# A change to a kernel

A Trainium2 kernel in raw Bass. Each change is traced through the code before it is run; then its result is given, and at the end why.

## The inputs

From the reference program:

~~~python
kernel_name = 'mk_macaron_d1_jaxref_r4_4761e6'
_drawn_inputs = setup_inputs
def setup_inputs(seed: int=0):
    np.random.seed(seed)
    _w = jnp.asarray
    def _L0_attn_setup():
        import jax, jax.numpy as jnp
        import numpy as np
        H = 256
        B_SZ = 4
        L = 512
        key = jax.random.key(seed)
        ks = jax.random.split(key, 7)
        s_in = 1.0 / np.sqrt(H)
        x = jax.random.normal(ks[0], (B_SZ, L, H), dtype=jnp.float32)
        W_proj = jax.random.uniform(ks[1], (4 * H, H), minval=-s_in, maxval=s_in, dtype=jnp.float32)
        W_delta = jax.random.uniform(ks[2], (H, H), minval=-s_in, maxval=s_in, dtype=jnp.float32)
        b_delta = jax.random.uniform(ks[3], (H,), minval=-s_in, maxval=s_in, dtype=jnp.float32)
        A = 0.02 * jax.random.normal(ks[4], (1, 1, H), dtype=jnp.float32)
        Bp = 0.02 * jax.random.normal(ks[5], (1, H, 1), dtype=jnp.float32)
        D = jnp.ones((1,), dtype=jnp.float32)
        return {'x': x, 'W_proj': W_proj, 'A': A, 'Bp': Bp, 'D': D, 'W_delta': W_delta, 'b_delta': b_delta}
    _L0_attn_in = _L0_attn_setup()
    def _L0_ffn_setup():
        import math
        import jax, jax.numpy as jnp
        import numpy as np
        CAPACITY_FACTOR = 1.25
        key = jax.random.key(seed)
        ks = jax.random.split(key, 5)
        B, S, H, F, E = (4, 1024, 256, 256, 32)
        scale_in = 1.0 / math.sqrt(H)
        scale_mid = 1.0 / math.sqrt(F)
        return {'x': jax.random.normal(ks[0], (B, S, H), dtype=jnp.float32), 'w_router': jax.random.normal(ks[1], (H, E), dtype=jnp.float32) * scale_in, 'w_gate': jax.random.normal(ks[2], (E, H, F), dtype=jnp.float32) * scale_in, 'w_up': jax.random.normal(ks[3], (E, H, F), dtype=jnp.float32) * scale_in, 'w_down': jax.random.normal(ks[4], (E, F, H), dtype=jnp.float32) * scale_mid}
    _L0_ffn_in = _L0_ffn_setup()
    _d = {'L0_attn_x': _L0_attn_in['x'], 'L0_attn_W_proj': _L0_attn_in['W_proj'], 'L0_attn_A': _L0_attn_in['A'], 'L0_attn_Bp': _L0_attn_in['Bp'], 'L0_attn_D': _L0_attn_in['D'], 'L0_attn_W_delta': _L0_attn_in['W_delta'], 'L0_attn_b_delta': _L0_attn_in['b_delta'], 'L0_ffn_w_router': _L0_ffn_in['w_router'], 'L0_ffn_w_gate': _L0_ffn_in['w_gate'], 'L0_ffn_w_up': _L0_ffn_in['w_up'], 'L0_ffn_w_down': _L0_ffn_in['w_down']}
    _x0 = _d['L0_attn_x']
    _d['L0_attn_x'] = jax.random.normal(jax.random.fold_in(jax.random.key(seed), 1), (8, 2048, 256), dtype=_x0.dtype)
    del _x0
    return _d
def setup_inputs(seed=0):
    import zlib
    import numpy as np
    out = dict(_drawn_inputs(seed))
    spreads = {}
    factors = {}
    for name, (base, spread) in spreads.items():
        noise = np.random.default_rng([zlib.crc32(name.encode()), seed]).standard_normal(out[name].shape)
        drawn = base * np.exp(spread * noise) if base else spread * noise
        out[name] = jnp.asarray(drawn.astype(out[name].dtype))
    for name, factor in factors.items():
        out[name] = (out[name] * factor).astype(out[name].dtype)
    return out
~~~

## The kernel

This version passes the check below. Parts that the changes do not touch are left out, as marked.

~~~python
from contextlib import ExitStack
import concourse.bass as bass
from concourse import mybir
ALU = mybir.AluOpType
ACT = mybir.ActivationFunctionType
AX = mybir.AxisListType.X
F32 = mybir.dt.float32
F32R = mybir.dt.float32r
BF16 = mybir.dt.bfloat16
U32 = mybir.dt.uint32
P = 128
H = 256
# ... lines 13 to 15 left out
BATCH, SEQ = 8, 2048
T = BATCH * SEQ
NT = T // P
TB = SEQ // P
# ... lines 20 to 22 left out
CH = 2
NC = TB // CH
NU = BATCH * NC
CT = CH * P
EPS = 1e-5
# ... lines 28 to 32 left out
XR = 3
NQ4 = NT // 4
PASSED = {}
def apart(eng):
    eng.sem_inc(PASSED[eng.engine], 1)
class Count:
    def __init__(self, sem, credit=0):
        self.sem, self.credit = sem, credit
    def at(self, n):
        assert n + self.credit >= 1
        return n + self.credit
    def grant(self, eng):
        eng.sem_inc(self.sem, self.credit)
class Links:
    def __init__(self, sem):
        self.sem, self.n = sem, 0
# ... lines 49 to 51 left out
def macaron(nc, x, w_proj0, w_delta_t, w_c, w_c_t, w_r_t, a_vec, b_vec, d_vec, b_delta,
            w_router, w_gate, w_up, w_down, c_f32, c_bf16, c_u32, out):
    with ExitStack() as ctx:
# ... lines 55 to 61 left out
        def count(name, credit=0):
            return Count(sem(name), credit)
        for eng in (nc.vector, nc.scalar, nc.gpsimd):
            PASSED[eng.engine] = sem("passed")
        x1_rows = nc.dram_tensor("x1_rows", [T, H], F32, kind="Internal").ap()
# ... lines 67 to 70 left out
        CF = sb([P, NF], name="cf")
# ... lines 72 to 82 left out
        REV = CF[:, 128:160]
        NHALF = CF[:, 160:168]
        PLACE = CF[:, 168:168 + ET]
        TRI = CB[:, 0:128]
        ONES = CB[:, 128:256]
        def mid(ap, n):
            return ap.unsqueeze(1).to_broadcast([P, n, ap.shape[1]])
        def last(ap, k):
            return ap.unsqueeze(2).to_broadcast([P, ap.shape[1], k])
        class Stream:
            X = sb([P, XR, TB, H], F32, name="x")
            SLOTS = 4 * XR
            loaded = [sem(f"x_in{k}") for k in range(4 * XR)]
            stored = [sem(f"x_out{k}") for k in range(4 * XR)]
            def __init__(self, turn, src, dst):
                self.first = turn * NQ4
                self.src = src.rearrange("(q j p) d -> q p j d", p=P, j=4)
                self.dst = dst.rearrange("(q j p) d -> q p j d", p=P, j=4)
            def pair(self, n):
                b = (n + 2 * self.first) // NC % XR
                return self.X[:, b, CH * n % TB:CH * n % TB + CH, :]
            def tile(self, k):
                return self.X[:, (k + 4 * self.first) // TB % XR, k % TB, :]
            def quarter(self, q):
                return self.X[:, (q + self.first) // 4 % XR, 4 * (q % 4):4 * (q % 4) + 4, :]
            def load(self, sp, q):
                use, slot = divmod(q + self.first, self.SLOTS)
                if use:
                    sp.wait_ge(self.stored[slot], 16 * use)
                sp.dma_start(self.quarter(q), self.src[q]).then_inc(self.loaded[slot], 16)
            def arrived(self, eng, q):
                use, slot = divmod(q + self.first, self.SLOTS)
                eng.wait_ge(self.loaded[slot], 16 * (use + 1))
            def store(self, sp, q, based):
                sp.wait_ge(based.sem, based.at(2 * q + 2))
                sp.dma_start(self.dst[q], self.quarter(q)).then_inc(self.stored[(q + self.first) % self.SLOTS], 16)
            def all_stored(self, sp):
                for k in range(self.SLOTS):
                    sp.wait_ge(self.stored[k], 16 * len(range(k, self.first + NQ4, self.SLOTS)))
        class Tail:
            def __init__(self, stack, tag, turn_banks, logit_banks, count_bank, groups, stream, slots):
                self.bt, self.bl, self.bc = turn_banks, logit_banks, count_bank
                self.groups, self.stream, self.slots = groups, stream, slots
                self.group_of = [g for g, (lo, hi) in enumerate(groups) for _ in range(lo, hi)]
                s = lambda shape, dt=F32, name="r": sb(shape, dt, stack, name)
                gt = CH * max(hi - lo for lo, hi in groups)
                self.bs = s([P, 2, gt, 6])
                self.mv = s([P, 2, gt, 2])
                self.rb, self.nb, self.ve, self.mn = (s([P, 2, TB]) for _ in range(4))
                self.s1, self.s2 = s([P, 2, TB]), s([P, 2, TB])
                self.xn = s([P, XR, TB, RW], F32, "xn")
                self.xt = s([P, 2, HC, CH, P])
                self.d = s([P, TB, E])
                self.cand = s([P, TB, E])
                self.oh = s([P, TB, E], BF16)
                self.small = s([P, 9, TB])
                self.slot = s([P, XR, TB], U32)
                self.carry = s([P, E], BF16)
                self.cr = s([P, E])
                self.stats_in = count(f"{tag}_bn")
# ... lines 143 to 148 stand in the diff
                self.evac = count(f"{tag}_evac", 2)
                self.logits = count(f"{tag}_logits", 2)
                self.shifted = count(f"{tag}_shifted", 2)
                self.chosen = count(f"{tag}_chosen")
                self.expd = count(f"{tag}_exp")
                self.ohd = count(f"{tag}_onehot")
                self.cnt = count(f"{tag}_count")
                self.cread = count(f"{tag}_count_read")
                self.carried = count(f"{tag}_carried")
                self.ready = count(f"{tag}_slots", 2)
                self.total = sem(f"{tag}_total")
                self.scattered = [sem(f"{tag}_scattered{k}") for k in range(XR)]
                self.pool_links = Links(sem(f"{tag}_pool"))
                self.post_links = Links(sem(f"{tag}_post"))
            def dve_setup(self, dve):
                self.shifted.grant(dve)
                self.ready.grant(dve)
                dve.memset(self.carry[:], 0.0).then_inc(self.carried.sem, 1)
            def dve_stats(self, dve, n):
                lo = self.groups[self.group_of[n]][0]
                for j in range(CH):
                    ins = dve.bn_stats(self.bs[:, self.group_of[n] % 2, CH * (n - lo) + j, :],
                                       self.stream.tile(CH * n + j))
                ins.then_inc(self.stats_in.sem, 1)
            def dve_aggr(self, dve, g):
                lo, hi = self.groups[g]
                dve.wait_ge(self.rdone.sem, self.rdone.at(g - 1))
                dve.wait_ge(self.stats_in.sem, self.stats_in.at(hi))
                apart(dve)
# ... lines 178 to 183 stand in the diff
                lo, hi = self.groups[g]
                t, r, n = lo // NC, lo // NC % 2, CH * (hi - lo)
                k = slice(CH * lo % TB, CH * lo % TB + n)
                if lo % NC == 0:
                    pool.wait_ge(self.ready.sem, self.ready.at(t - 1))
                    pool.wait_ge(self.normed.sem, self.normed.at(NC * (t - 1)))
                    pool.wait_ge(self.based.sem, self.based.at(NC * (t - 1)))
                pool.wait_ge(self.stats.sem, self.stats.at(g + 1))
                apart(pool)
                links = self.pool_links
                nc.gpsimd.tensor_scalar(self.ve[:, r, k], self.mv[:, g % 2, 0:n, 1], EPS, None, ALU.add)
                nc.gpsimd.tensor_scalar(self.mn[:, r, k], self.mv[:, g % 2, 0:n, 0], -1.0, None,
                                        ALU.mult).then_inc(links.sem, 1)
                pool.wait_ge(links.sem, links.next())
                apart(pool)
                nc.gpsimd.tensor_tensor(self.rb[:, r, k], self.ve[:, r, k], NHALF[:, 0:n],
                                        ALU.pow).then_inc(links.sem, 1)
                pool.wait_ge(links.sem, links.next())
                apart(pool)
                nc.gpsimd.tensor_tensor(self.nb[:, r, k], self.mn[:, r, k], self.rb[:, r, k],
                                        ALU.mult).then_inc(self.rdone.sem, 1)
                nc.gpsimd.tensor_scalar(self.s1[:, r, k], self.rb[:, r, k], 0.5, 1.0, ALU.mult, ALU.add)
                pool.wait_ge(self.rdone.sem, self.rdone.at(g + 1))
# ... lines 207 to 212 stand in the diff
                pool.wait_ge(self.scaled.sem, self.scaled.at(self.group_of[n] + 1))
                apart(pool)
                for j in range(CH):
                    k = CH * n % TB + j
                    x_t = self.stream.tile(CH * n + j)
                    ins = nc.gpsimd.tensor_scalar(x_t, x_t, self.s1[:, t % 2, k:k + 1], self.s2[:, t % 2, k:k + 1],
                                                  ALU.mult, ALU.add)
                ins.then_inc(self.based.sem, 1)
            def pool_scatter(self, pool, t, tiles):
                pool.wait_ge(self.ready.sem, self.ready.at(t + 1))
                apart(pool)
                for k in tiles:
                    nc.gpsimd.indirect_dma_start(
                        out=self.slots, out_offset=bass.IndirectOffsetOnAxis(ap=self.slot[:, t % XR, k:k + 1], axis=0),
                        in_=self.xn[:, t % XR, k, :], in_offset=None, bounds_check=DROP - 1, oob_is_err=False,
                    ).then_inc(self.scattered[t % XR], 16)
            def all_scattered(self, pool):
                for k in range(XR):
                    pool.wait_ge(self.scattered[k], 16 * TB * len(range(k, BATCH, XR)))
            def act_setup(self, act):
                self.evac.grant(act)
                self.normed.grant(act)
            def act_norm(self, act, n):
                t = n // NC
                if n % NC == 0 and t >= XR:
                    act.wait_ge(self.scattered[t % XR], 16 * TB * (t // XR))
                act.wait_ge(self.rdone.sem, self.rdone.at(self.group_of[n] + 1))
                apart(act)
                for j in range(CH):
                    k = CH * n % TB + j
                    ins = act.activation(self.xn[:, t % XR, k, 0:H], self.stream.tile(CH * n + j), ACT.Identity,
                                         bias=self.nb[:, t % 2, k:k + 1], scale=self.rb[:, t % 2, k:k + 1])
                ins.then_inc(self.normed.sem, 1)
            def act_evac(self, act, n):
                act.wait_ge(self.turned.sem, self.turned.at(n + 1))
                act.wait_ge(self.logits.sem, self.logits.at(n - 1))
                act.copy(self.xt[:, n % 2].rearrange("p a b c -> p (a b c)"),
                         ps[:, self.bt[n % len(self.bt)], :]).then_inc(self.evac.sem, 1)
            def act_base(self, act, n):
                t = n // NC
                act.wait_ge(self.normed.sem, self.normed.at(n + 1))
                act.wait_ge(self.scaled.sem, self.scaled.at(self.group_of[n] + 1))
                apart(act)
                for j in range(CH):
                    k = CH * n % TB + j
                    x_t = self.stream.tile(CH * n + j)
                    ins = act.activation(x_t, x_t, ACT.Identity, bias=self.s2[:, t % 2, k:k + 1],
                                         scale=self.s1[:, t % 2, k:k + 1])
                ins.then_inc(self.based.sem, 1)
            def act_exp(self, act, t):
                act.wait_ge(self.chosen.sem, self.chosen.at(t + 1))
                act.activation(self.d[:], self.d[:], ACT.Exp).then_inc(self.expd.sem, 1)
            def pe_setup(self, pe):
                self.logits.grant(pe)
            def pe_turn(self, pe, n):
                pe.wait_ge(self.normed.sem, self.normed.at(n + 1))
                pe.wait_ge(self.evac.sem, self.evac.at(n + 1 - len(self.bt)))
                for j in range(CH):
                    for h in range(HC):
                        o = (h * CH + j) * P
                        ins = pe.transpose(ps[:, self.bt[n % len(self.bt)], o:o + P],
                                           self.xn[:, n // NC % XR, CH * n % TB + j, h * P:(h + 1) * P], IDENT)
                ins.then_inc(self.turned.sem, 1)
            def pe_logits(self, pe, n):
                t = n // NC
                pe.wait_ge(self.evac.sem, self.evac.at(n + 1))
                if n % NC == 0:
                    pe.wait_ge(self.shifted.sem, self.shifted.at(t + 1 - len(self.bl)))
                for j in range(CH):
                    k = CH * n % TB + j
# ... lines 283 to 286 left out
            def pe_count(self, pe, t):
# ... lines 288 to 292 left out
                pe.matmul(ct, ONES, mid(self.carry[:], TB), start=True, stop=False, skip_group_check=True)
                for j in range(TB - 1):
                    pe.matmul(ct[:, j + 1:, :], ONES, mid(self.oh[:, j, :], TB - 1 - j), start=False, stop=False,
# ... lines 296 to 302 left out
            def dve_empty(self, dve):
# ... lines 304 to 308 left out
                dve.tensor_scalar(free, free, float(BIG), None, ALU.mult).then_inc(links.sem, 1)
                dve.wait_ge(links.sem, links.next())
                dve.tensor_copy(EMPTY[:], free)
            def post(self, dve, t, step):
                links, s = self.post_links, self.small
                lg = ps[:, self.bl[t % len(self.bl)], :].rearrange("p (t e) -> p t e", e=E)
                ct = ps[:, self.bc, :].rearrange("p (t e) -> p t e", e=E)
                mx, rr, se, gt, ci, acc, t1, t2, std = (s[:, k, :] for k in range(9))
                row = self.xn[:, t % XR]
                if step == 0:
                    dve.wait_ge(self.logits.sem, self.logits.at(NC * t + NC))
                    dve.reduce_max(mx, lg, AX).then_inc(links.sem, 1)
                    dve.wait_ge(links.sem, links.next())
                    dve.tensor_tensor(self.d[:], lg, last(mx, E), ALU.subtract).then_inc(self.shifted.sem, 1)
                if step == 1:
                    dve.wait_ge(self.shifted.sem, self.shifted.at(t + 1))
                    dve.scalar_tensor_tensor(self.cand[:], self.d[:], 0.0, mid(REV, TB), ALU.is_ge,
                                             ALU.mult).then_inc(self.chosen.sem, 1)
                    dve.wait_ge(self.chosen.sem, self.chosen.at(t + 1))
                    dve.reduce_max(rr, self.cand[:], AX).then_inc(links.sem, 1)
                    dve.wait_ge(links.sem, links.next())
                    dve.tensor_tensor(self.oh[:], mid(REV, TB), last(rr, E), ALU.is_equal).then_inc(self.ohd.sem, 1)
                if step == 2:
                    dve.tensor_tensor(std, self.ve[:, t % 2, :], self.rb[:, t % 2, :], ALU.mult)
                    dve.tensor_scalar(row[:, :, R_B], self.mn[:, t % 2, :], -1.0, None, ALU.mult)
                    dve.tensor_copy(row[:, :, R_ID].bitcast(U32), TOK[:, TB * t:TB * t + TB])
                    dve.wait_ge(self.expd.sem, self.expd.at(t + 1))
                    dve.reduce_sum(se, self.d[:], AX).then_inc(links.sem, 1)
                    dve.wait_ge(links.sem, links.next())
                    dve.tensor_scalar(row[:, :, R_A], std, 0.5, None, ALU.add)
                    dve.reciprocal(gt, se).then_inc(links.sem, 1)
                    dve.wait_ge(links.sem, links.next())
                if step == 3:
                    dve.wait_ge(self.cnt.sem, self.cnt.at(t + 1))
                    dve.tensor_tensor(self.cand[:], self.oh[:], ct, ALU.mult).then_inc(self.cread.sem, 1)
                    dve.wait_ge(self.cread.sem, self.cread.at(t + 1))
                    dve.reduce_sum(ci, self.cand[:], AX)
                    dve.reduce_sum(self.cr[:], self.oh[:].rearrange("p t e -> p e t"), AX).then_inc(links.sem, 1)
                    dve.wait_ge(links.sem, links.next())
                    dve.tensor_scalar(acc, ci, float(CAP), None, ALU.is_le)
                    dve.scalar_tensor_tensor(t1, rr, float(-CAP), ci, ALU.mult, ALU.add).then_inc(links.sem, 1)
                    dve.tensor_tensor(self.carry[:], self.carry[:], self.cr[:], ALU.add).then_inc(self.carried.sem, 1)
                    dve.wait_ge(links.sem, links.next())
                    dve.scalar_tensor_tensor(t2, t1, float(DROP - 1 - BIG), acc, ALU.add, ALU.mult).then_inc(links.sem, 1)
                    dve.scalar_tensor_tensor(row[:, :, R_G], gt, 0.5, acc, ALU.mult, ALU.mult)
                    dve.wait_ge(links.sem, links.next())
                    dve.tensor_scalar(t1, t2, float(BIG), None, ALU.add).then_inc(links.sem, 1)
                    dve.wait_ge(links.sem, links.next())
                    dve.tensor_copy(self.slot[:, t % XR, :], t1).then_inc(self.ready.sem, 1)
        def fill(sp, k, slots, n):
            rows = slots.rearrange("(n p k) d -> n p (k d)", p=P, k=FR)
            sp.dma_start(rows[n], ZERO[:]).then_inc(filled[k], 16)
        def batches(S, at):
            return [t for t in range(BATCH) if NC * t + at == S]
        def route():
            with ExitStack() as st:
                stream = Stream(0, x, x1_rows)
                groups = []
                for t in range(BATCH):
# ... lines 368 to 374 stand in the diff
                WIN = sb([P, 6, H], F32, st, "win")
                DV = sb([P, 1], F32, st, "dv")
                WT = sb([P, 2, H], F32, st, "wt")
                block = st.enter_context(nc.Block())
                @block.sync
                def _(sp):
                    sp.dma_start(CF[:], c_f32).then_inc(s_const, 16)
                    for q in range(4):
                        stream.load(sp, q)
                    sp.dma_start(CB[:], c_bf16).then_inc(s_const, 16)
                    sp.dma_start(TOK[:], c_u32).then_inc(s_const, 16)
                    sp.dma_start(WR[:], w_router.rearrange("(a p) e -> p a e", p=P)).then_inc(s_const, 16)
                    for k, w in enumerate((w_proj0, w_delta_t, w_r_t)):
                        sp.dma_start(WIN[:, 2 * k:2 * k + 2, :], w.rearrange("(a p) e -> p a e", p=P)).then_inc(s_w, 16)
                    sp.dma_start(DV[:], d_vec.to_broadcast([P, 1])).then_inc(s_w, 16)
                    for q in range(4, 8):
                        stream.load(sp, q)
# ... lines 392 to 399 stand in the diff
                            stream.load(sp, q - 1 + 4 * XR)
# ... lines 401 to 413 stand in the diff
                            for t in batches(S, SCATTER + u):
                                tail.pool_scatter(pool, t, (2 * u, 2 * u + 1))
                    tail.all_scattered(pool)
                @block.scalar
                def _(act):
                    tail.act_setup(act)
                    tail.based.grant(act)
                    for S in range(NU + 12):
                        for t in batches(S, POST + 2):
                            tail.act_exp(act, t)
                        if S < NU:
                            tail.act_norm(act, S)
                        if 0 <= S - 1 < NU:
                            tail.act_evac(act, S - 1)
                        if 0 <= S - BASE < NU:
                            tail.act_base(act, S - BASE)
                @block.vector
# ... lines 431 to 436 stand in the diff
                                tail.post(dve, t, q)
                        for g, (lo, hi) in enumerate(groups):
                            if lo - LEAD == S:
                                for n in range(lo, hi):
# ... lines 441 to 447 stand in the diff
                            dve.tensor_scalar(WIN[:, 4:6, :], WIN[:, 4:6, :], DV[:, 0:1], None,
                                              ALU.mult).then_inc(s_prepd, 1)
                            dve.wait_ge(s_prepd, 2)
                            dve.tensor_copy(WA[:, 0:2, :], WT[:])
                            dve.tensor_copy(WA[:, 4:6, :], WIN[:, 4:6, :]).then_inc(s_prepd, 1)
                            dve.wait_ge(s_prepd, 3)
                            dve.tensor_tensor(WA[:, 2:4, :], WT[:], WA[:, 0:2, :].bitcast(F32),
                                              ALU.subtract).then_inc(s_prepd, 1)
                            dve.tensor_tensor(WA[:, 6:8, :], WIN[:, 4:6, :], WA[:, 4:6, :].bitcast(F32),
                                              ALU.subtract).then_inc(s_prepd, 1)
                    tail.dve_empty(dve)
                @block.tensor
                def _(pe):
                    pe.wait_ge(s_const, 64)
                    tail.pe_setup(pe)
                    for S in range(NU + 12):
                        if S == 4:
                            pe.wait_ge(s_w, 64)
                            for kh in range(HC):
                                for j in range(HC):
                                    ins = pe.matmul(ps[:, 5, kh * H:(kh + 1) * H], WIN[:, j, kh * P:(kh + 1) * P],
                                                    WIN[:, 2 + j, :], start=(j == 0), stop=(j == HC - 1))
                            ins.then_inc(s_prep, 1)
                        for t in batches(S, POST + 2):
                            tail.pe_count(pe, t)
                        if S < NU:
                            tail.pe_turn(pe, S)
                        if 0 <= S - 1 < NU:
                            tail.pe_logits(pe, S - 1)
                    tail.pe_total(pe)
        NQ = (ET + 1) // 2
        GR, YR = 3, 3
        w_in = sem("e_w_in")
        xg_in = [sem(f"e_xg_in{r}") for r in range(GR)]
        y_out = [sem(f"e_y_out{r}") for r in range(YR)]
        whi = count("e_whi")
        wlo = count("e_wlo", 1)
        masked = count("e_id_masked")
        oidx = count("e_oidx")
        based = count("e_base")
        turned = count("e_turned")
        xhi = count("e_xhi")
        xlo = count("e_xlo", 2)
        gu = count("e_gu", 4)
        silu = count("e_silu")
        hm = count("e_h", 2)
        hhi = count("e_hhi")
        hlo = count("e_hlo", 2)
        yd = count("e_y", 2 * NQ)
        ysum = count("e_ysum", 2)
        def experts(turn, slots, rows):
            with ExitStack() as st:
                first, end = turn * E, turn * E + E
                WRAW = sb([P, 6, F], F32, st, "wraw")
                WS = sb([P, 2, 2, 6, F], F32R, st, "ws")
                XG = sb([P, GR, ET, RW], F32, st, "xg")
                XS = sb([P, 2, HC, CAP], F32R, st, "xs")
                SG = sb([P, 2, SL], F32, st, "sg")
                HF = sb([P, 2, SL], F32, st, "hf")
                HS = sb([P, 2, HC, CAP], F32R, st, "hs")
# ... lines 508 to 513 left out
                def _(sp):
                    views = [w.rearrange("e (a p) f -> e p a f", p=P) for w in (w_gate, w_up, w_down)]
                    slot_rows = slots.rearrange("(e k p) d -> e p k d", p=P, k=ET)
                    def weights(e):
                        sp.wait_ge(wlo.sem, wlo.at(3 * e))
                        for k, v in enumerate(views):
                            sp.dma_start(WRAW[:, 2 * k:2 * k + 2, :], v[e % E]).then_inc(w_in, 16)
                    def slots_in(e):
                        if e >= GR:
                            sp.wait_ge(turned.sem, turned.at(NQ * (e - GR + 1)))
                            sp.wait_ge(based.sem, based.at(e - GR + 1))
# ... lines 525 to 539 left out
                def _(pool):
                    def base(e):
# ... lines 542 to 544 left out
                        apart(pool)
                        for k in range(ET):
                            ins = nc.gpsimd.tensor_scalar(
                                YS[:, e % YR, k, :], XG[:, e % GR, k, 0:H], XG[:, e % GR, k, R_A:R_A + 1],
                                XG[:, e % GR, k, R_B:R_B + 1], ALU.mult, ALU.add)
                        ins.then_inc(based.sem, 1)
                    def scatter(e):
                        pool.wait_ge(oidx.sem, oidx.at(e + 1))
                        for q in range(NQ):
                            pool.wait_ge(ysum.sem, ysum.at(NQ * e + q + 1))
                            apart(pool)
# ... lines 556 to 610 left out
                def _(dve):
                    if turn == 0:
                        for c in (wlo, xlo, hm, hlo, ysum):
                            c.grant(dve)
                    def split_w(e, k):
                        dve.wait_ge(whi.sem, whi.at(3 * e + k + 1))
                        w = slice(2 * k, 2 * k + 2)
                        dve.tensor_tensor(WS[:, e % 2, 1, w], WRAW[:, w], WS[:, e % 2, 0, w].bitcast(F32),
                                          ALU.subtract).then_inc(wlo.sem, 1)
                    def x_lo(e, q):
                        dve.wait_ge(xhi.sem, xhi.at(NQ * e + q + 1))
                        o = ps[:, q % 2, :].rearrange("p (a b) -> p a b", a=HC)[:, :, 0:widths[q]]
                        s = slice(2 * P * q, 2 * P * q + widths[q])
                        dve.tensor_tensor(XS[:, 1, :, s], o, XS[:, 0, :, s].bitcast(F32),
                                          ALU.subtract).then_inc(xlo.sem, 1)
                    def h_lo(e, m):
                        dve.wait_ge(hhi.sem, hhi.at(4 * e + m + 1))
                        c, f = divmod(m, 2)
                        s = slice(SL * c, SL * c + SL)
                        dve.tensor_tensor(HS[:, 1, f, s], HF[:, m % 2, :], HS[:, 0, f, s].bitcast(F32),
                                          ALU.subtract).then_inc(hlo.sem, 1)
                    def out_index(e):
# ... lines 633 to 635 left out
                        apart(dve)
# ... lines 637 to 641 left out
                    def y_sum(e, q):
                        dve.wait_ge(yd.sem, yd.at(NQ * e + q + 1))
                        if q == 0:
                            dve.wait_ge(based.sem, based.at(e + 1))
                            apart(dve)
                        for j in range(widths[q] // P):
                            k = 2 * q + j
                            ins = dve.scalar_tensor_tensor(
                                YS[:, e % YR, k, :], ps[:, 6 + (NQ * e + q) % 2, j * H:(j + 1) * H],
                                XG[:, e % GR, k, R_G:R_G + 1], YS[:, e % YR, k, :], ALU.mult, ALU.add)
# ... lines 652 to 656 left out
                    for e in range(first, end):
                        more = e + 1 < end
                        for m in range(5):
                            if m < 4:
                                dve.wait_ge(silu.sem, silu.at(4 * e + m + 1))
                                dve.wait_ge(hlo.sem, hlo.at(4 * e + m - 1))
                                dve.tensor_tensor(HF[:, m % 2, :], ps[:, 3 + 2 * (m % 2), 0:SL], SG[:, m % 2, :],
                                                  ALU.mult).then_inc(hm.sem, 1)
# ... lines 665 to 681 left out
                def _(pe):
                    if turn == 0:
                        for c in (gu, yd):
                            c.grant(pe)
# ... lines 686 to 698 left out
                    def product(dst, left, right):
                        terms = [(a, b, k) for k in range(HC) for a, b in ((0, 0), (0, 1), (1, 0))]
                        for n, (a, b, k) in enumerate(terms):
# ... lines 702 to 733 left out
        def attention():
            with ExitStack() as st:
                BG, BX, BY, BC = 0, 1, 3, 7
                BZ = (2, 6)
                stream = Stream(1, x1_rows, out)
                groups = [(2 * q, 2 * q + 2) for q in range(NQ4)]
                tail = Tail(st, "p3", (4,), (5,), BC, groups, stream, slots2)
# ... lines 741 to 744 left out
                RA, NA, VEA, MNA = (s([P, 2, TB]) for _ in range(4))
                BSA, MVA = s([P, 2, 4, 6]), s([P, 2, 4, 2])
                XA = s([P, TB, H + 1])
# ... lines 748 to 756 left out
                stats_in = count("a_bn")
                stats = count("a_stats")
                rstd = count("a_rstd", 2)
                normed = count("a_normed", NC + 1)
# ... lines 761 to 783 left out
                def at(S, lag):
                    return [S - lag] if 0 <= S - lag < NU else []
                @block.sync
                def _(sp):
                    for q in range(4):
                        stream.load(sp, q)
                    for dst, src in ((WC, w_c), (WCT, w_c_t)):
                        sp.dma_start(dst[:], src.rearrange("(a p) e -> p a e", p=P)).then_inc(s_w, 16)
                    for k, v in enumerate((a_vec, b_vec, b_delta)):
                        sp.dma_start(VEC[:, k, :], v).then_inc(s_w, 16)
                    for q in range(4, 4 * XR):
                        stream.load(sp, q)
                    for q in range(NQ4):
                        stream.store(sp, q, tail.based)
                        if q >= 1 and q - 1 + 4 * XR < NQ4:
                            stream.load(sp, q - 1 + 4 * XR)
                    stream.all_stored(sp)
                @block.gpsimd
                def _(pool):
                    tail.pool_setup(pool)
                    tail.based.grant(pool)
                    rstd.grant(pool)
                    def a_rstd(p):
                        a, r = p // 4, p // 4 % 2
                        if p % 4 == 0:
                            pool.wait_ge(normed.sem, normed.at(NC * (a - 1)))
                        pool.wait_ge(stats.sem, stats.at(p + 1))
                        apart(pool)
                        k = slice(4 * (p % 4), 4 * (p % 4) + 4)
                        nc.gpsimd.tensor_scalar(VEA[:, r, k], MVA[:, p % 2, :, 1], EPS, None, ALU.add)
                        nc.gpsimd.tensor_scalar(MNA[:, r, k], MVA[:, p % 2, :, 0], -1.0, None,
                                                ALU.mult).then_inc(a_links.sem, 1)
                        pool.wait_ge(a_links.sem, a_links.next())
                        apart(pool)
                        nc.gpsimd.tensor_tensor(RA[:, r, k], VEA[:, r, k], NHALF[:, 0:4],
                                                ALU.pow).then_inc(a_links.sem, 1)
                        pool.wait_ge(a_links.sem, a_links.next())
                        apart(pool)
                        nc.gpsimd.tensor_tensor(NA[:, r, k], MNA[:, r, k], RA[:, r, k],
                                                ALU.mult).then_inc(rstd.sem, 1)
                    for S in range(FIRST, LAST + NC):
# ... lines 825 to 827 left out
                        for u in range(NC):
# ... lines 829 to 832 left out
                        for n in at(S, RES + 1):
                            if n % 2 == 1:
                                tail.pool_rstd(pool, n // 2)
                    tail.all_scattered(pool)
                @block.scalar
                def _(act):
                    tail.act_setup(act)
                    normed.grant(act)
                    da_done.grant(act)
# ... lines 842 to 844 left out
                    def a_norm(n):
                        a, c = n // NC, n % NC
                        if a >= 1:
                            act.wait_ge(b_turned.sem, b_turned.at(n - NC + 1))
                        act.wait_ge(rstd.sem, rstd.at(n // 2 + 1))
                        apart(act)
                        for j in range(CH):
                            k = CH * c + j
                            ins = act.activation(XA[:, k, 0:H], stream.tile(CH * n + j), ACT.Identity,
                                                 bias=NA[:, a % 2, k:k + 1], scale=RA[:, a % 2, k:k + 1])
                        ins.then_inc(normed.sem, 1)
# ... lines 856 to 894 left out
                def _(dve):
                    for c in (sums_read, x_lo_done, softplus_done, scanned, x_added):
                        c.grant(dve)
# ... lines 898 to 900 left out
                    dve.tensor_scalar(NBD, BD, -1.0, None, ALU.mult).then_inc(s_set, 1)
                    dve.tensor_tensor(ABD, A1, BD, ALU.mult).then_inc(s_set, 1)
                    dve.wait_ge(s_set, 2)
                    def a_stats(p):
                        stream.arrived(dve, p)
                        for j in range(4):
                            ins = dve.bn_stats(BSA[:, p % 2, j, :], stream.tile(4 * p + j))
                        ins.then_inc(stats_in.sem, 1)
                    def a_aggr(p):
                        dve.wait_ge(rstd.sem, rstd.at(p - 1))
                        dve.wait_ge(stats_in.sem, stats_in.at(p + 1))
                        apart(dve)
                        for j in range(4):
                            ins = dve.bn_aggr(MVA[:, p % 2, j, :], BSA[:, p % 2, j, :])
                        ins.then_inc(stats.sem, 1)
                    def a_sums(a):
                        dve.wait_ge(gram_done.sem, gram_done.at(NC * a + NC))
                        dve.tensor_copy(GS[:], ps[:, BG, 0:NG]).then_inc(gram_read.sem, 1)
                    def a_factors(a):
                        dve.wait_ge(sums_done.sem, sums_done.at(a + 1))
                        dve.wait_ge(residual_done.sem, residual_done.at(NC * (a - 1)) if a >= 1 else 1)
# ... lines 922 to 924 left out
                        for n, (l, r) in enumerate(((WC[:, 0, :], GS[:, 0:H]), (WC[:, 1, 0:P], sums[:, 0:P]),
                                                    (WC[:, 1, P:H], GS[:, H + 1:H + 1 + P]))):
                            o = (0, H, H + P)[n]
                            ins = dve.tensor_tensor_reduce(out=scratch[:, o:o + l.shape[1]], in0=l, in1=r, scale=1.0,
                                                           scalar=0.0, op0=ALU.mult, op1=ALU.add,
# ... lines 930 to 932 left out
                        dve.tensor_tensor(uv[:, 2, 1:2], uv[:, 2, 1:2], uv[:, 3, 0:1], ALU.add).then_inc(f_links.sem, 1)
                        dve.wait_ge(f_links.sem, f_links.next())
                        dve.tensor_tensor(uv[:, 0, :], uv[:, 2, :], B1, ALU.mult)
                        dve.tensor_tensor(uv[:, 1, :], sums[:, P:P + HC], B1, ALU.mult).then_inc(sums_read.sem, 1)
                        dve.wait_ge(sums_read.sem, sums_read.at(a + 1))
                        for n in range(2):
                            for h in range(HC):
                                ins = dve.tensor_scalar(DIAG[:, a % 2, n, h, :], IDENT, uv[:, n, h:h + 1], None, ALU.mult)
# ... lines 941 to 946 left out
                    def softplus(n):
                        dve.wait_ge(log_done.sem, log_done.at(n + 1))
                        for h in range(HC):
                            ins = dve.scalar_tensor_tensor(AB[:, n % 2, h, :], ps[:, BZ[n % 2], h * CT:(h + 1) * CT],
                                                           NBD[:, h:h + 1], AB[:, n % 2, h, :], ALU.max, ALU.add)
                        ins.then_inc(softplus_done.sem, 1)
                    def scan(n):
# ... lines 954 to 956 left out
                        for h in range(HC):
                            start = 0.0 if n % NC == 0 else CC[:, 1 - n % 2, h, CT - 1:CT]
                            ins = dve.tensor_tensor_scan(CC[:, n % 2, h, :], BD[:, h:h + 1].to_broadcast([P, CT]),
                                                         AB[:, n % 2, h, :], start, ALU.add, ALU.add)
                        ins.then_inc(scanned.sem, 1)
                    def x_new(n):
                        dve.wait_ge(residual_done.sem, residual_done.at(n + 1))
                        x_t = stream.pair(n).rearrange("p a b -> p (a b)")
                        dve.tensor_tensor(x_t, x_t, ps[:, BY, :], ALU.add).then_inc(x_added.sem, 1)
                    for S in range(FIRST, LAST):
# ... lines 967 to 990 left out
                        for n in at(S, RES):
                            dve.wait_ge(x_added.sem, x_added.at(n + 1))
                            apart(dve)
                            tail.dve_stats(dve, n)
                            if n % 2 == 1:
                                tail.dve_aggr(dve, n // 2)
# ... lines 997 to 1000 left out
                def _(pe):
                    tail.pe_setup(pe)
                    residual_done.grant(pe)
                    pe.wait_ge(s_w, 80)
                    def gram(n):
                        a, c = n // NC, n % NC
                        pe.wait_ge(normed.sem, normed.at(n + 1))
                        if c == 0 and a >= 1:
                            pe.wait_ge(gram_read.sem, gram_read.at(a))
                        for j in range(CH):
                            x_c = XA[:, CH * c + j, :]
                            first = c == 0 and j == 0
                            end = c == NC - 1 and j == CH - 1
# ... lines 1014 to 1029 left out
                    def turn(n):
                        pe.wait_ge(normed.sem, normed.at(n + 1))
                        pe.wait_ge(x_lo_done.sem, x_lo_done.at(n))
                        for h in range(HC):
                            for j in range(CH):
                                o = h * CT + j * P
                                ins = pe.transpose(ps[:, BX, o:o + P], XA[:, CH * n % TB + j, h * P:(h + 1) * P], IDENT)
                        ins.then_inc(b_turned.sem, 1)
                    terms = [(a, b, k) for k in range(HC) for a, b in ((0, 0), (0, 1), (1, 0))]
                    def delta(n):
                        pe.wait_ge(x_lo_done.sem, x_lo_done.at(n + 1))
                        pe.wait_ge(softplus_done.sem, softplus_done.at(n - 1))
                        for h in range(HC):
                            for i, (a, b, k) in enumerate(terms):
# ... lines 1044 to 1047 left out
                    def residual(n):
                        t = n // NC
                        if n % NC == 0:
# ... lines 1051 to 1054 left out
                        for j in range(CH):
                            for i, (a, b, k) in enumerate(terms):
                                pe.matmul(ps[:, BY, j * H:(j + 1) * H], XS[:, n % 3, a, k, j * P:(j + 1) * P],
                                          WA[:, 4 + 2 * b + k, :], start=(i == 0), stop=False, skip_group_check=True)
                            for i, src in enumerate((YT, CC)):
# ... lines 1060 to 1126 left out
~~~

## The check

Each version is built for the chip and then run in the instruction-level simulator with its race detector on. The run must end, and the outputs must be finite and agree with the reference within bounds. A version can fail by a data race, a semaphore race, a deadlock, NaN or inf, wrong values, a read of memory that it has not written, or a refusal by the build. The simulator fills memory that was never written with NaN and refuses most reads of bytes that still belong to an earlier tile.

## Change 1, to the kernel above

~~~diff
--- before.py
+++ after.py
@@ -143,6 +143,8 @@
                 self.stats = count(f"{tag}_stats")
                 self.rdone = count(f"{tag}_rstd", 2)
                 self.scaled = count(f"{tag}_scaled")
+                self.powered = count(f"{tag}_power")
+                self.aggregated = count(f"{tag}_moments")
                 self.normed = count(f"{tag}_normed", NC + 1)
                 self.based = count(f"{tag}_based", NC + 1)
                 self.turned = count(f"{tag}_turned")
@@ -178,6 +180,13 @@
                 for i in range(CH * (hi - lo)):
                     ins = dve.bn_aggr(self.mv[:, g % 2, i, :], self.bs[:, g % 2, i, :])
                 ins.then_inc(self.stats.sem, 1)
+            def dve_moments(self, dve, g):
+                lo, hi = self.groups[g]
+                dve.wait_ge(self.stats_in.sem, self.stats_in.at(hi))
+                apart(dve)
+                for i in range(CH * (hi - lo)):
+                    ins = dve.bn_aggr(self.mv[:, g % 2, i, :], self.bs[:, g % 2, i, :])
+                ins.then_inc(self.aggregated.sem, 1)
             def pool_setup(self, pool):
                 self.rdone.grant(pool)
             def pool_rstd(self, pool, g):
@@ -207,6 +216,37 @@
                 apart(pool)
                 nc.gpsimd.tensor_scalar(self.s2[:, r, k], self.nb[:, r, k], 0.5, None,
                                         ALU.mult).then_inc(self.scaled.sem, 1)
+            def dve_shift(self, dve, g):
+                lo, hi = self.groups[g]
+                t, r, n = lo // NC, lo // NC % 2, CH * (hi - lo)
+                k = slice(CH * lo % TB, CH * lo % TB + n)
+                if lo % NC == 0:
+                    dve.wait_ge(self.normed.sem, self.normed.at(NC * (t - 1)))
+                    dve.wait_ge(self.based.sem, self.based.at(NC * (t - 1)))
+                dve.wait_ge(self.aggregated.sem, self.aggregated.at(g + 1))
+                dve.tensor_scalar(self.mn[:, r, k], self.mv[:, g % 2, 0:n, 0], -1.0, None, ALU.mult)
+                dve.tensor_scalar(self.ve[:, r, k], self.mv[:, g % 2, 0:n, 1], EPS, None,
+                                  ALU.add).then_inc(self.stats.sem, 1)
+            def pool_power(self, pool, g):
+                lo, hi = self.groups[g]
+                r, n = lo // NC % 2, CH * (hi - lo)
+                k = slice(CH * lo % TB, CH * lo % TB + n)
+                pool.wait_ge(self.stats.sem, self.stats.at(g + 1))
+                apart(pool)
+                nc.gpsimd.tensor_tensor(self.rb[:, r, k], self.ve[:, r, k], NHALF[:, 0:n],
+                                        ALU.pow).then_inc(self.powered.sem, 1)
+            def dve_factors(self, dve, g):
+                lo, hi = self.groups[g]
+                r, n = lo // NC % 2, CH * (hi - lo)
+                k = slice(CH * lo % TB, CH * lo % TB + n)
+                dve.wait_ge(self.powered.sem, self.powered.at(g + 1))
+                apart(dve)
+                dve.tensor_tensor(self.nb[:, r, k], self.mn[:, r, k], self.rb[:, r, k],
+                                  ALU.mult).then_inc(self.rdone.sem, 1)
+                dve.tensor_scalar(self.s1[:, r, k], self.rb[:, r, k], 0.5, 1.0, ALU.mult, ALU.add)
+                dve.wait_ge(self.rdone.sem, self.rdone.at(g + 1))
+                dve.tensor_scalar(self.s2[:, r, k], self.nb[:, r, k], 0.5, None,
+                                  ALU.mult).then_inc(self.scaled.sem, 1)
             def pool_base(self, pool, n):
                 t = n // NC
                 pool.wait_ge(self.normed.sem, self.normed.at(n + 1))
@@ -368,7 +408,7 @@
                     w = 2 if t in (0, BATCH - 1) else 4
                     groups += [(NC * t + lo, NC * t + lo + w) for lo in range(0, NC, w)]
                 tail = Tail(st, "p1", (0, 1), (2, 3), 4, groups, stream, slots1)
-                LEAD, POST, SCATTER, BASE = 4, 9, 13, 3
+                LEAD, POST, SCATTER, BASE = 6, 9, 13, 3
                 s_const = sem("const_in")
                 s_w = sem("w_in")
                 s_prep, s_prepd = sem("prep"), sem("prep_done")
@@ -392,8 +432,8 @@
                     sp.wait_ge(zeroed, 1)
                     for n in range(NFILL):
                         fill(sp, 0, slots1, n)
-                        if n % 2 == 1 and n // 2 < 4:
-                            stream.load(sp, 8 + n // 2)
+                    for q in range(8, 4 * XR):
+                        stream.load(sp, q)
                     for q in range(NQ4):
                         stream.store(sp, q, tail.based)
                         if q >= 1 and q - 1 + 4 * XR < NQ4:
@@ -401,13 +441,12 @@
                     stream.all_stored(sp)
                 @block.gpsimd
                 def _(pool):
-                    tail.pool_setup(pool)
                     nc.gpsimd.memset(ZERO[:], 0.0).then_inc(zeroed, 1)
                     pool.wait_ge(s_const, 64)
                     for S in range(-LEAD, NU + SCATTER):
                         for g, (lo, hi) in enumerate(groups):
                             if lo - LEAD == S:
-                                tail.pool_rstd(pool, g)
+                                tail.pool_power(pool, g)
                         if S == SCATTER:
                             pool.wait_ge(filled[0], 16 * NFILL)
                         for u in range(NC):
@@ -431,6 +470,7 @@
                 def _(dve):
                     dve.wait_ge(s_const, 64)
                     tail.dve_setup(dve)
+                    tail.rdone.grant(dve)
                     for S in range(-LEAD, NU + 13):
                         for q in range(4):
                             for t in batches(S, POST + q):
@@ -441,7 +481,11 @@
                                     if n % 2 == 0:
                                         stream.arrived(dve, n // 2)
                                     tail.dve_stats(dve, n)
-                                tail.dve_aggr(dve, g)
+                                tail.dve_moments(dve, g)
+                                tail.dve_shift(dve, g)
+                        for g, (lo, hi) in enumerate(groups):
+                            if lo - LEAD + 1 == S:
+                                tail.dve_factors(dve, g)
                         if S == 2:
                             dve.wait_ge(s_prep, 1)
                             dve.tensor_copy(WT[:], ps[:, 5, :].rearrange("p (a b) -> p a b", a=2)).then_inc(s_prepd, 1)
~~~

### Trace

1. The diff, hunk by hunk.
- Tail `__init__`: two new counts, `powered` and `aggregated`, both with credit 0.
- `dve_moments`: `dve_aggr` without the `rdone.at(g - 1)` wait. It touches `bs` and `mv` and increments `aggregated`.
- `dve_shift`: `mn` and `ve` move to the Vector engine; it waits on `normed`, `based` and `aggregated` and increments `stats`. `pool_power`: `rb` on GpSimd, waits on `stats`, increments `powered`. `dve_factors`: `nb`, `s1` and `s2` on Vector, increments `rdone` and `scaled`.
- `route`: LEAD goes from 4 to 6.
- sync: quarters 8 to 11 are loaded after all the fills.
- gpsimd: `pool_setup` goes and `pool_power` replaces `pool_rstd`.
- vector: `tail.rdone.grant(dve)` is added, and `dve_moments`, `dve_shift` and, one trip later, `dve_factors` are called.

2. Constants. TB = 2048/128 = 16, CH = 2, NC = 8, NU = 64. Groups: batch 0 has w = 2, so g 0..3 start at lo = 0, 2, 4, 6. Batch 1 has w = 4, so g 4, 5 start at lo = 8, 12. Batch 2 has g 6, 7 at lo = 16, 20. The widest slice is 8 columns, and NHALF has 160:168, 8 columns, so `NHALF[:, 0:n]` fits.

3. Do the semaphores have one owner each? `rdone` in p1 is granted by Vector with 2 and raised only by `dve_factors`; `pool_rstd` and `pool_setup` are no longer called there. `stats`, `aggregated` and `scaled` are raised by Vector only, `powered` by GpSimd only. The attention tail still calls `tail.pool_setup(pool)` and `tail.pool_rstd`, on its own p3 counts. Every wait is on a monotone count from one queue.

4. Does `mv[:, g % 2]` survive without the `rdone` wait? Its only p1 reader is now `dve_shift(g)`, on the same queue as `dve_moments(g + 2)`, which writes it. `dve_shift(g)` waits for `aggregated.at(g + 1)`, so the read after write is covered. Before g + 2 writes, Vector has passed `powered.at(g + 1)` in `dve_factors(g)` whenever the groups stand two or more trips apart. GpSimd raises that only after `stats`, which sits on the last instruction reading `mv`. This closes.

5. Read after write in the new chain. `ve` carries the `stats` increment, and GpSimd waits for it. `rb` carries `powered`, which `dve_factors` waits for. `mn` was issued before `ve` on the in-order Vector queue, and the round trip through GpSimd follows. `s2` waits on `rdone.at(g + 1)` for `nb`. All operands are SBUF fp32 and GpSimd touches no PSUM. Closed.

6. What of the removed waits in `pool_rstd`? At a batch's first group it had three: `ready.at(t - 1)`, `normed.at(NC * (t - 1))` and `based.at(NC * (t - 1))`. `dve_shift` keeps the last two. `ready` is raised by the last instruction of `post` step 3, so `ready.at(t - 1)` meant that `post` of batch t-2 had ended. Which reads did it protect? Step 2 of `post` reads `self.ve[:, t % 2, :]`, `self.rb[:, t % 2, :]` and `self.mn[:, t % 2, :]`. Batches t-2 and t share that half.

7. Does Vector program order replace it? Step 2 of batch b runs at S = 8b + 9 + 2 = 8b + 11, so for b = t-2 at S = 8t - 5. The first group of batch t runs `dve_shift` at S = lo - LEAD = 8t - 6. For t = 2 that is S = 10 against S = 11 for `post(dve, 0, 2)`. The write comes first. With LEAD = 4 the trip would have been 12, after the read; with 6 the order is reversed.

8. Follow t = 2. At S = 10 `dve_shift` for g = 6 has r = 0 and k = 0:8, and writes `mn[:, 0, 0:8]` and `ve[:, 0, 0:8]` with batch 2's values. At S = 11 `post(dve, 0, 2)` takes `std` from `ve[:, 0, :]` and R_B from `mn[:, 0, :]`. Columns 0..7 of batch 0's rows therefore get batch 2's mean and variance. `base(e)` in `experts` multiplies by R_A and adds R_B, so finite wrong values follow.

9. The same place with `rb`: GpSimd at S = 10 runs `pool_power` for g = 6. It waits only for `stats.at(7)`, raised by `dve_shift` at Vector's S = 10, and then writes `rb[:, 0, 0:8]`. Vector's next `powered.at(7)` wait is in `dve_factors` for lo = 16, at lo - 6 + 1 = 11. In trip 11 the `post` loop comes before the factors loop. So `dve.tensor_tensor(std, self.ve[...], self.rb[...], ALU.mult)` is issued with no wait for this power. Does anything order the read before the write? GpSimd's wait precedes the read in Vector's order, and no later one stands between. Other Vector waits at S = 10 and 11 (`shifted`, `chosen`, links, the loads, `stats_in`, `normed`, `based`, `aggregated`, `expd`) do not come from that GpSimd instruction. The write and the read of `rb[:, 0, 0:8]` are unordered both ways. Step 1 for batch 0 runs at S = 10 before the shift, so it gives no edge either.

10. Could a deadlock come before? At Vector S = 10 the shift waits for `normed.at(8)` and `based.at(8)`, that is `act_base(7)`, in ScalarE's trip 10. Before it stand `act_norm(10)`, whose group g = 4 got its factors at S = 3, and `act_evac(9)`, which needs PE's trip 9 and `logits.at(8)` from PE's trip 8. `act_exp(0)` is at trip 11, later. PE's `pe_count(0)` is at trip 11 too. `pe_logits(8)` waits `shifted.at(0)`, met by the grant. No cycle up to the race.

11. Other buffers at t = 2. `s1`, `s2` and `nb` for g = 6 are written after the shift's `based` and `normed` waits, so ScalarE's reads of batch 0 are finished. Batch 0's `ve` reads on GpSimd were followed by `powered` waits in the earlier factors. `rb` reads by `act_norm` are covered through `normed` and then `stats`. Only the `post` read lacks cover.

12. Loads. `stream.arrived` for quarters 8, 9 is needed at S = 10. Sync issues quarters 8..11 after fills that wait only for `zeroed`, and `use` is 0 for those quarters. Quarter 12 is needed at S = 18, and its load comes after `store(1)`, which needs `act_base(3)` at trip 6. No cycle.

13. Weighing. Two faults share one cause, the lost `ready` wait with LEAD at 6. The unordered GpSimd write of `rb[:, 0, 0:8]` against Vector's read in `post` step 2 exists on every schedule and is met during the run. The overwritten `ve` gives wrong finite values, seen only when outputs are compared. The forecast is that the race detector stops the version first, with a data race on `rb`.

Verdict before the run: it fails with a data race (chance of passing: 3 in 100).

### Result

The version failed with a data race.

~~~text
RaceCondition: Single-core race (core 0)
READ(r_65) without proper synchronization with prior op WRITE(r_65) which is DVE instruction #124, but this READ is only synchronized with DVE instructions through #122.
Prior Instruction I-1771 : DVE TensorScalarPtr out=[dt.float32@r_65_set:[[32, 128], [1, 8]]] in=[dt.float32@r_62_set+1:[[32, 128], [2, 8]], 0.00001] op0=AluOpType.add reverse0=False op1=AluOpType.bypass reverse1=False apply_transpose=False is_tensor_scalar_addr=False is_scalar_tensor_tensor=False is_tensor_tensor_scan=False negate_second_output=False  update:S[p1_stats_79]++1
Current Instruction I-1772 : DVE TensorTensor out=[dt.float32@r_74_set+128:[[144, 128], [1, 16]]] in=[dt.float32@r_65_set:[[32, 128], [1, 16]], dt.float32@r_63_set:[[32, 128], [1, 16]]] op=AluOpType.mult 
~~~

## Trying a fix

Step 7 holds. Write I-1771 is `ve[:, 0, 0:8]` for g = 6 (r_65, DVE #124); I-1772 is post's `std` read, synchronized only through #122. `LEAD` = 6 inverted them. At 5, both fall in trip 11, post first, which also cures `mn` and step 9's `rb`.

~~~diff
--- before.py
+++ after.py
@@ -409,5 +409,5 @@
                     groups += [(NC * t + lo, NC * t + lo + w) for lo in range(0, NC, w)]
                 tail = Tail(st, "p1", (0, 1), (2, 3), 4, groups, stream, slots1)
-                LEAD, POST, SCATTER, BASE = 6, 9, 13, 3
+                LEAD, POST, SCATTER, BASE = 5, 9, 13, 3
                 s_const = sem("const_in")
                 s_w = sem("w_in")
~~~

The first shift of batch t now runs at 8t - 5, after `post(dve, t - 2, 2)` in the same trip. That step's link waits follow its reads of `ve`, `rb` and `mn`, and the later `stats` increment orders GpSimd's power behind them. The shift waits for `act_base(8t - 9)`, in ScalarE's trip 8t - 6, which needs no later Vector trip. Space and counts stay the same. The remaining risk is a hazard in a left-out line or one that the first race hid. Chance of passing: 87 in 100.

The patched version passed the check.

The pass confirms that LEAD 5 orders the reads of `post` step 2 before the next shift, and through `stats` before the power. It does not test the `ve`, `mn` and `rb` hazards one by one, and no chip ran it. The patch cures the fault and gives up one trip of the lead. The order rests on `LEAD`, on `POST` and on the `post` loop standing before the groups loop in the trip, as no wait replaces `ready`. The attention tail keeps `pool_rstd` and needs no mend.

## Why change 1 failed

The Trainium skill's page on VectorE's perf modes says that the DRAIN after a Vector instruction does not make a Vector read after a Vector write safe, and names a semaphore among the cures. Change 1 put the write of `ve` before the read in `post` with no wait between them. Before the change, `pool.wait_ge(self.ready.sem, self.ready.at(t - 1))` kept the halves apart.

On a chip (not run) a stale read of `ve` would still return batch 0's value. `mn` is written before `ve` and read after `std`, so harm is likely there: batch 0's rows would get batch 2's means.

The trace in hindsight. Steps 6 and 7 decided it: the lost `ready` wait and trips 10 against 11.

The trace did not name the reported pair as a race: it missed that no wait stands between the write of `ve` and its read, so that the read is not ordered after the write's completion.

Step 8, "Columns 0..7 of batch 0's rows therefore get batch 2's mean and variance": not assured for the variance, since the read of `ve` may be stale and then returns batch 0's own value.

Step 13, "with a data race on `rb`": the message reports `ve`, with both instructions on Vector. Its "seen only when outputs are compared" is likewise false for `ve`.

Step 9's `rb` race follows from the code, but no run shows it. The patched version has neither fault. No deciding step rested on left-out lines; step 10 took the increment of `logits` in `pe_logits`, which is not printed, as given.

To carry over. When a lead over a reused buffer grows or a reuse wait is dropped, compare the place of the next write with that of the last read, by trip and by order within the trip. If the write is issued first on the same engine, look for a wait before calling it merely wrong values.
